# A change to a kernel

A Trainium2 kernel in raw Bass. Each change is traced through the code before it is run; then its result is given, and at the end why.

## The inputs

From the reference program:

~~~python
kernel_name = 'mk_seq_postln_d1_jaxref_r4_c9e7ab'
_drawn_inputs = setup_inputs
def setup_inputs(seed: int=0):
    np.random.seed(seed)
    _w = jnp.asarray
    def _L0_attn_setup():
        import jax, jax.numpy as jnp
        import numpy as np
        B, T, D_MODEL, D_STATE = (8, 512, 256, 64)
        key = jax.random.key(seed)
        ks = jax.random.split(key, 11)
        def lecun(k, shape):
            fan_in = shape[0]
            return jax.random.normal(k, shape, jnp.float32) / jnp.sqrt(jnp.float32(fan_in))
        return {'x': jax.random.normal(ks[0], (B, T, D_MODEL), jnp.float32), 'W_in': lecun(ks[1], (D_MODEL, D_STATE)), 'b_in': jnp.zeros((D_STATE,), jnp.float32), 'W_gate': lecun(ks[2], (D_MODEL, D_MODEL)), 'b_gate': jnp.zeros((D_MODEL,), jnp.float32), 'A': lecun(ks[3], (D_STATE, D_STATE)), 'Bm': lecun(ks[4], (D_STATE, D_STATE)), 'C': lecun(ks[5], (D_MODEL, D_STATE)), 'D': lecun(ks[6], (D_MODEL, D_STATE)), 'W_out': lecun(ks[7], (D_MODEL, D_MODEL)), 'b_out': jnp.zeros((D_MODEL,), jnp.float32)}
    _L0_attn_in = _L0_attn_setup()
    def _L0_ffn_setup():
        import jax, jax.numpy as jnp
        import numpy as np
        def _binarize(w):
            alpha = jax.lax.stop_gradient(jnp.mean(jnp.abs(w), axis=1, keepdims=True))
            bw = alpha * jnp.sign(w)
            return w + jax.lax.stop_gradient(bw - w)
        key = jax.random.key(seed)
        k1, k2, k3, k4, k5 = jax.random.split(key, 5)
        D, H = (256, 1024)
        x = jax.random.normal(k1, (64, 196, D), dtype=jnp.float32)
        w1 = jax.random.normal(k2, (H, D), dtype=jnp.float32) * 0.02
        b1 = jax.random.normal(k3, (H,), dtype=jnp.float32) * 0.02
        w2 = jax.random.normal(k4, (D, H), dtype=jnp.float32) * 0.02
        b2 = jax.random.normal(k5, (D,), dtype=jnp.float32) * 0.02
        return {'x': x, 'w1': w1, 'b1': b1, 'w2': w2, 'b2': b2}
    _L0_ffn_in = _L0_ffn_setup()
    _d = {'L0_attn_x': _L0_attn_in['x'], 'L0_attn_W_in': _L0_attn_in['W_in'], 'L0_attn_b_in': _L0_attn_in['b_in'], 'L0_attn_W_gate': _L0_attn_in['W_gate'], 'L0_attn_b_gate': _L0_attn_in['b_gate'], 'L0_attn_A': _L0_attn_in['A'], 'L0_attn_Bm': _L0_attn_in['Bm'], 'L0_attn_C': _L0_attn_in['C'], 'L0_attn_D': _L0_attn_in['D'], 'L0_attn_W_out': _L0_attn_in['W_out'], 'L0_attn_b_out': _L0_attn_in['b_out'], 'L0_ffn_w1': _L0_ffn_in['w1'], 'L0_ffn_b1': _L0_ffn_in['b1'], 'L0_ffn_w2': _L0_ffn_in['w2'], 'L0_ffn_b2': _L0_ffn_in['b2']}
    _x0 = _d['L0_attn_x']
    _d['L0_attn_x'] = jax.random.normal(jax.random.fold_in(jax.random.key(seed), 1), (2, 4096, 256), dtype=_x0.dtype)
    del _x0
    return _d
def setup_inputs(seed=0):
    import zlib
    import numpy as np
    out = dict(_drawn_inputs(seed))
    spreads = {'L0_attn_b_in': (0.0, 0.52), 'L0_attn_b_gate': (0.0, 0.727), 'L0_attn_b_out': (0.0, 0.1)}
    factors = {'L0_ffn_b1': 8.0, 'L0_ffn_b2': 2.923}
    for name, (base, spread) in spreads.items():
        noise = np.random.default_rng([zlib.crc32(name.encode()), seed]).standard_normal(out[name].shape)
        drawn = base * np.exp(spread * noise) if base else spread * noise
        out[name] = jnp.asarray(drawn.astype(out[name].dtype))
    for name, factor in factors.items():
        out[name] = (out[name] * factor).astype(out[name].dtype)
    return out
~~~

## The kernel

This version passes the check below. Parts that the changes do not touch are left out, as marked.

~~~python
from contextlib import ExitStack
import concourse.bass as bass
from concourse import mybir
F32 = mybir.dt.float32
F16 = mybir.dt.float16
F32R = mybir.dt.float32r
I32 = mybir.dt.int32
ALU = mybir.AluOpType
ACT = mybir.ActivationFunctionType
AX = mybir.AxisListType
P = 128
STEPS = 4
RING = 3
WARM = 40
LN_EPS = 1e-5
GUESS_TOLERANCE = 2.0 ** -18
X_SCALE = 1024.0
TOP = 2.0 ** 14
EXPONENT_BITS = 0x7F800000
def gated_rnn_ffn(nc, x, W_in, b_in, W_gate, b_gate, A, Bm, C, D, W_out, b_out, w1, b1, w2, b2, out):
    BATCH, T, DM = x.shape
    NS = A.shape[0]
    H = w1.shape[0]
    KD = DM // P
    HC = H // P
    CHUNKS = P // BATCH
    L = T // CHUNKS
    NB = L // STEPS
    N = STEPS * P
    T0 = L - WARM
    B0 = T0 // STEPS
    LATE = 5
    GATED = NB - LATE
    PREP = 10
    assert NS == 64 and KD == 2 and L % STEPS == 0 and T0 % STEPS == 0 and N == 512 and HC == 8
    assert (NB - 1 - B0) % RING == 0 and GATED == NB - B0 + 1
    x_rows = x.rearrange("b (c s) d -> (b c) s d", s=L)
    out_rows = out.rearrange("b (c s) d -> (b c) s d", s=L)
    with ExitStack() as ctx:
        def sb(name, shape, dt=F32):
            return ctx.enter_context(nc.sbuf_tensor(name, shape, dt))
        def sem(name):
            return ctx.enter_context(nc.semaphore(name))
# ... lines 44 to 67 left out
        with nc.sbuf_tensor("neg_w1", [P, HC, DM], F16) as neg_w1, nc.sbuf_tensor("x_load", [P, STEPS, DM], F32) as x_load:
# ... lines 69 to 78 left out
        bank = [ctx.enter_context(nc.psum_tensor(f"bank{i}", [P, N], F32)) for i in range(8)]
# ... lines 80 to 85 left out
        s_x0 = [sem(f"first_step_in{i}") for i in range(STEPS)]
        s_xin = [sem(f"x_block_in{i}") for i in range(RING)]
        s_const = sem("constants_ready")
        s_ident = sem("identity_steps")
# ... lines 90 to 148 left out
        s_st = sem("out_stored")
        def xrow_buf(slot):
            return gT[:, slot].rearrange("p k n -> p (k n)").rearrange("p (s d) -> p s d", d=DM)
        def rows_of(buf, n):
            return buf[:, n].rearrange("p k n -> p (k n)").rearrange("p (s d) -> p s d", d=DM)
        x1T = xT[:, :, :, :].rearrange("p b k n -> p b (k n)").bitcast(F16).rearrange(
            "p b (h s k r) -> p b h s k r", h=2, s=STEPS, k=KD)
        STAGED = 4
# ... lines 157 to 177 left out
        def apart(eng):
            eng.wait_ge(s_const, 3)
        block = ctx.enter_context(nc.Block())
        @block.sync
        def _(sp):
            for s in range(STEPS):
                sp.dma_start(xrow_buf(0)[:, s, :], x_rows[:, T0 + s, :]).then_inc(s_x0[s], 16)
            for o in range(1, RING):
                sp.dma_start(xrow_buf(o), x_rows[:, T0 + o * STEPS:T0 + (o + 1) * STEPS, :]).then_inc(s_xin[o], 16)
            with sp.Fori(0, (NB - 1 - B0) // RING - 1) as i:
                for q in range(RING):
                    sp.wait_ge(s_xt, i * (RING * STEPS) + (q + 1) * STEPS)
                    sp.dma_start(xrow_buf(q), x_rows[:, bass.ds(i * (RING * STEPS) + (T0 + (RING + q) * STEPS), STEPS), :]
                                 ).then_inc(s_xin[q], 16)
            for o in range(NB - B0 - 1, NB):
                block_o = (B0 + o) % NB
                sp.wait_ge(s_xt, (o - RING + 1) * STEPS)
                sp.dma_start(xrow_buf(o % RING), x_rows[:, block_o * STEPS:(block_o + 1) * STEPS, :]
                             ).then_inc(s_xin[o % RING], 16)
            sp.dma_start(w1_stage, w1.rearrange("(p j) d -> p j d", j=HC)).then_inc(s_w12, 16)
            sp.dma_start(w2_stage, w2.rearrange("(k p) h -> p k h", p=P)).then_inc(s_w12, 16)
# ... lines 199 to 216 left out
        def _(pool):
# ... lines 218 to 233 left out
            def align(n, steps):
                for step in steps:
                    apart(pool)
                    pool.wait_ge(s_shift, n * STEPS + step)
                    pool.tensor_copy(hu[0:NS, bass.ds(n * STEPS + step, 1), :],
                                     hu[0:NS, bass.ds(n * STEPS + step + 1, 1), :]).then_inc(s_shift, 1)
            def mix(n):
                for m in range(KD):
                    apart(pool)
                    pool.wait_ge(s_t, n * KD + m + 1)
                    pool.tensor_tensor(gT[:, n, m, :], gT[:, n, m, :], xT[:, n, m, :], ALU.subtract).then_inc(s_ys, 1)
            def add_bias(n):
                apart(pool)
                pool.wait_ge(s_xl, n * 16 + 16)
                pool.tensor_tensor(x1_rows[:, :, :], x_load[:, :, :],
                                   half_b_out[:, None, :].broadcast_to([P, STEPS, DM]), ALU.add).then_inc(s_xb, 1)
            def residual(n):
                apart(pool)
                pool.wait_ge(s_x1, n * 2 + 2)
                pool.tensor_tensor(rows_of(gT, n), x1_rows[:, :, :],
                                   b2_row[:, None, :].broadcast_to([P, STEPS, DM]), ALU.add).then_inc(s_x1b, 1)
            def second_sum(n):
                apart(pool)
                pool.wait_ge(s_fin, n * 2 + 2)
                pool.wait_ge(s_x1b, n + 1)
                pool.tensor_tensor(rows_of(gT, n), fin[:, :, :], rows_of(gT, n), ALU.add).then_inc(s_r2, 1)
            def first_rstd(n, pair):
                apart(pool)
                pool.wait_ge(s_v1, n * 2 + pair + 1)
                pool.tensor_tensor(rstd[:, 0, 2 * pair:2 * pair + 2], rstd[:, 0, 2 * pair:2 * pair + 2],
                                   neg_half[:, 0:2], ALU.pow).then_inc(s_rs1, 1)
            def second_rstd(n):
                apart(pool)
                pool.wait_ge(s_v2, n + 1)
                pool.tensor_tensor(rstd[:, 1, :], rstd[:, 1, :], neg_half[:, :], ALU.pow).then_inc(s_rs2, 1)
            def iteration(n, stage_y, stage_a, final, align_next=True):
                if stage_y:
                    mix(n + 2)
                if final:
                    second_sum(n - 1)
                if stage_y and align_next:
                    align(n + 3, range(STEPS - 1))
                if stage_a:
                    first_rstd(n + 1, 0)
                if stage_y and align_next:
                    align(n + 3, (STEPS - 1,))
                if stage_a:
# ... lines 281 to 299 left out
            add_bias(1)
            iteration(0, True, True, False)
            with pool.Fori(1, NB - 3) as i:
                iteration(i, True, True, True)
            iteration(NB - 3, True, True, True, align_next=False)
            iteration(NB - 2, False, True, True)
            iteration(NB - 1, False, False, True)
            pool.wait_ge(s_fin, NB * 2 - 1)
            pool.wait_ge(s_x1b, NB)
# ... lines 309 to 315 left out
        def _(act):
# ... lines 317 to 325 left out
            with act.Fori(B0, NB) as j:
                for s in range(STEPS):
                    act.wait_ge(s_scan, j * STEPS + (s + 1 - T0))
                    nc.scalar.activation(hu[0:NS, bass.ds(j * STEPS + s + 1, 1), :],
                                         bank[6 + s % 2][0:NS, None, 0:P], ACT.Tanh).then_inc(s_h, 1)
            def gate(j, m):
                act.wait_ge(s_gmm, j * KD + m + 1)
                nc.scalar.activation(gT[:, j, m, :], bank[m][:, :], ACT.Sigmoid,
                                     bias=b_gate_col[:, m:m + 1]).then_inc(s_g, 1)
            def sweep1_block(j, second, first):
                for s in range(STEPS):
                    act.wait_ge(s_scan, j * STEPS + (WARM + s + 1))
                    nc.scalar.activation(hu[0:NS, bass.ds(j * STEPS + s + 1, 1), :],
                                         bank[6 + s % 2][0:NS, None, 0:P], ACT.Tanh).then_inc(s_h, 1)
                    if s == 0 and second is not None:
                        gate(second, 1)
                    if s == 2 and first is not None:
                        gate(first, 0)
            act.wait_ge(s_wb, 32)
            with act.Fori(0, B0 - 1) as j:
                sweep1_block(j, None, None)
            sweep1_block(B0 - 1, None, 0)
            with act.Fori(B0, NB) as j:
                sweep1_block(j, j - B0, j - (B0 - 1))
            gate(GATED - 1, 1)
            act.wait_ge(s_sgn, 2)
            for n in (GATED, GATED + 1):
                for m in range(KD):
                    gate(n, m)
            act.wait_ge(s_flag, 1)
            differ = act.value_load(flag_i[0:1, 0:1], min_val=0, max_val=NS)
            with act.If(differ):
                with act.Fori(0, CHUNKS) as r:
                    with act.Fori(0, L // 2) as j:
                        for s in range(2):
                            act.wait_ge(s_rscan, r * L + j * 2 + s + 1)
                            nc.scalar.activation(hu[0:NS, bass.ds(j * 2 + s + 1, 1), :],
                                                 bank[6 + s][0:NS, None, 0:P], ACT.Tanh).then_inc(s_rh, 1)
            def ys_high(n, m, first=False):
                act.wait_ge(s_ys, n * KD + m + 1)
                if m == 0 and not first:
                    act.wait_ge(s_omm, n * 2)
                nc.scalar.activation(ys_hi[:, m, :], gT[:, n, m, :], ACT.Copy).then_inc(s_yhi, 1)
            def x1_hi(n, pair):
                act.wait_ge(s_x1t, n * 2 + pair + 1)
                nc.scalar.activation(
                    x1T[:, n, 0, 2 * pair:2 * pair + 2].rearrange("p s k r -> p (s k r)"),
                    bank[6 + pair][:, :], ACT.Copy, scale=X_SCALE).then_inc(s_xhi, 1)
            def iteration(n, stage_y, stage_a, first=False):
                for c in range(HC):
                    act.wait_ge(s_f1, n * HC + c + 1)
                    if not (first and c < 2):
                        act.wait_ge(s_hlo, n * HC + c - 1)
                    nc.scalar.activation(g32[:, c % 2, :], bank[4 + c % 2][:, :], ACT.Gelu, bias=b1_col[:, c:c + 1],
                                         scale=alpha1[:, c:c + 1]).then_inc(s_gelu, 1)
                    act.wait_ge(s_gelu, n * HC + c + 1)
                    if not (first and c < 3):
                        act.wait_ge(s_f2, n * HC + c - 2 if c >= 3 else n * HC + (-1, 0, 0)[c])
                    nc.scalar.activation(hid[:, c % 3, 0, :], g32[:, c % 2, :], ACT.Copy,
                                         scale=hid_scale[:, 0:1]).then_inc(s_hhi, 1)
                    if stage_y and c == 2:
                        for m in range(KD):
                            ys_high(n + 2, m)
                    if stage_a and c in (5, 6):
                        x1_hi(n + 1, c - 5)
            for n in range(GATED + 2, NB):
                for m in range(KD):
                    gate(n, m)
                if n == GATED + 2:
                    for m in range(KD):
                        ys_high(0, m, first=True)
            for pair in range(2):
                x1_hi(0, pair)
            nc.scalar.activation(small[0:1, 29:30], ident[0:1, 0:1], ACT.Gelu)
            for m in range(KD):
                ys_high(1, m)
            act.wait_ge(s_scale, 1)
            iteration(0, True, True, first=True)
            with act.Fori(1, NB - 2) as i:
                iteration(i, True, True)
            iteration(NB - 2, False, True)
            iteration(NB - 1, False, False)
        @block.tensor
        def _(pe):
            def transpose_step(o, s, slot, wait_bank=True):
                if wait_bank:
                    pe.wait_ge(s_xtr, o * STEPS - STEPS + s + 1)
                for k in range(KD):
                    done = nc.tensor.transpose(bank[s][:, k * P:(k + 1) * P],
                                               xrow_buf(slot)[:, s, k * P:(k + 1) * P], ident[:, :])
                done.then_inc(s_xt, 1)
            def u_part(o, j, half, k, wait_bank=True):
                if k == 0:
                    pe.wait_ge(s_xtr, o * STEPS + 2 * half + 2)
                    if wait_bank:
                        pe.wait_ge(s_u, o * 2 - 2 + half + 1)
                done = nc.tensor.matmul(bank[4 + half][:, 0:N // 2], w_in[:, k, :],
                                        xT[:, j, k, half * (N // 2):(half + 1) * (N // 2)],
                                        start=(k == 0), stop=(k == KD - 1))
                if k == KD - 1:
                    done.then_inc(s_umm, 1)
            def scan_step(t, parity, done_sem):
                nc.tensor.matmul(bank[6 + parity][0:NS, 0:P], w_rec[:, :], hu[:, t, :],
                                 start=True, stop=True).then_inc(done_sem, 1)
            def arrived(o):
                return 16 * (o // RING + (1 if o % RING else 0))
            def feed(s, o, j, slot, slot2, loads2):
                if s == 0:
                    for tile in range(1, STEPS):
                        transpose_step(o, tile, slot)
                if s == 1:
                    u_part(o, j, 0, 0)
                if s == 2:
                    u_part(o, j, 0, 1)
                    u_part(o, j, 1, 0)
                if s == 3:
                    u_part(o, j, 1, 1)
                    if slot2 is not None:
                        pe.wait_ge(s_xin[slot2], loads2)
                        transpose_step(o + 1, 0, slot2)
            def keep_warm(products):
                for i in range(products):
                    nc.tensor.matmul(bank[7][:, 0:P], hu[0:NS, 0, :], hu[0:NS, 0, :], start=True, stop=True)
            pe.wait_ge(s_h0, 1)
            keep_warm(6)
            pe.wait_ge(s_const, 2)
            for half in range(2):
                for s in (2 * half, 2 * half + 1):
                    pe.wait_ge(s_x0[s], 16)
                    transpose_step(0, s, 0, wait_bank=False)
                    keep_warm(1)
                keep_warm(1)
                if half == 0:
                    pe.wait_ge(s_win, 16)
                    pe.wait_ge(s_h0, 2)
                for k in range(KD):
                    u_part(0, B0, half, k, wait_bank=False)
            pe.wait_ge(s_xin[1], arrived(1))
            transpose_step(1, 0, 1)
            pe.wait_ge(s_wrec, 32)
            def sweep0_block(o, q, nxt, loads2):
                j = o + B0
                for s in range(STEPS):
                    pe.wait_ge(s_u, o * 2 + s // 2 + 1)
                    pe.wait_ge(s_h, o * STEPS + s + 1)
                    scan_step(j * STEPS + s, s % 2, s_scan)
                    feed(s, o + 1, nxt, (q + 1) % RING, (q + 2) % RING, loads2)
            with pe.Fori(0, (NB - 1 - B0) // RING) as i:
                for q in range(RING):
                    sweep0_block(i * RING + q, q, i * RING + (q + 1 + B0), i * 16 + arrived(q + 2))
            sweep0_block(NB - 1 - B0, (NB - 1 - B0) % RING, 0, arrived(NB - 1 - B0 + 2))
            def gate_product(j, m, k, first=False):
                if k == 0 and not first:
                    pe.wait_ge(s_g, j * KD - KD + m + 1)
                done = nc.tensor.matmul(bank[m][:, :], w_gate[:, k, m * P:(m + 1) * P], xT[:, j, k, :],
                                        start=(k == 0), stop=(k == KD - 1))
                if k == KD - 1:
                    done.then_inc(s_gmm, 1)
            def gate_block(j):
                for m in range(KD):
                    for k in range(KD):
                        gate_product(j, m, k)
            pe.wait_ge(s_guess, 1)
            def sweep1_step(j, s):
                pe.wait_ge(s_h, j * STEPS + (1 + WARM + s))
                scan_step(j * STEPS + s, s % 2, s_scan)
            for j in range(B0 - 1):
                o = NB - B0 + 1 + j
                for s in range(STEPS):
                    pe.wait_ge(s_u, (o - 1) * 2 + s // 2 + 1)
                    sweep1_step(j, s)
                    feed(s, o, j + 1, o % RING, (o + 1) % RING if o + 1 < NB else None, arrived(o + 1))
            pe.wait_ge(s_wb, 32)
            for s in range(STEPS):
                pe.wait_ge(s_u, (NB - 1) * 2 + s // 2 + 1)
                sweep1_step(B0 - 1, s)
                gate_product(0, s // 2, s % 2, first=True)
            def gated_block(j, beside=None):
                for s in range(STEPS):
                    sweep1_step(j, s)
                    gate_product(j - (B0 - 1), s // 2, s % 2)
                    if beside is not None:
                        beside(s)
            def prepare_signs(s):
                if s == 0:
                    pe.wait_ge(s_sgn, 2)
                    for k in range(KD):
                        for j in range(HC):
                            done = nc.tensor.transpose(bank[2 + k][:, :].bitcast(F16)[:, j * P:(j + 1) * P],
                                                       w1_sgn[:, j, k * P:(k + 1) * P], ident16[:, :])
                        done.then_inc(s_wtp, 1)
                if s == 1:
                    for j in range(HC):
                        for k in range(KD):
                            at = (j % 4) * DM + k * P
                            done = nc.tensor.transpose(bank[4 + j // 4][:, :].bitcast(F16)[:, at:at + P],
                                                       w2_sgn[:, k, :].rearrange("p (q j) -> p q j", j=HC)[:, :, j],
                                                       ident16[:, :])
                        if j % 4 == 3:
                            done.then_inc(s_wtp, 1)
            def prepare_rows(s):
                if s == 0:
                    pe.wait_ge(s_wc, 96)
                    pe.wait_ge(s_wt, 1)
                    for k in range(KD):
                        done = nc.tensor.transpose(bank[2][:, k * P:(k + 1) * P], cd_stage[:, k, :], ident[:, :])
                    done.then_inc(s_cdp, 1)
                    pe.wait_ge(s_dg, 2)
                    pe.wait_ge(s_wt, 2)
                    for k in range(KD):
                        done = nc.tensor.matmul(bank[3][:, k * P:(k + 1) * P], ones, diag[:, k, :], start=True, stop=True)
                    done.then_inc(s_a2p, 1)
                    pe.wait_ge(s_prep, 4)
                    pe.wait_ge(s_wt, 3)
                    nc.tensor.transpose(bank[4][0:1, 0:P], bound_max, ident[:, :]).then_inc(s_mt, 1)
                if s == 2:
                    pe.wait_ge(s_m1, 1)
                    pe.wait_ge(s_wt, 4)
                    nc.tensor.matmul(bank[5][:, 0:1], ones[0:1, :], bound_all, start=True,
                                     stop=True).then_inc(s_mb, 1)
            with pe.Fori(B0, PREP) as j:
                gated_block(j)
            gated_block(PREP, prepare_signs)
            gated_block(PREP + 1, prepare_rows)
            with pe.Fori(PREP + 2, NB) as j:
                gated_block(j)
            gate_block(GATED)
            pe.wait_ge(s_cmp, 3)
            nc.tensor.matmul(bank[6][0:1, 0:1], gap_flag, ones[0:NS, 0:1], start=True, stop=True).then_inc(s_cnt, 1)
            gate_block(GATED + 1)
            pe.wait_ge(s_flag, 1)
            differ = pe.value_load(flag_i[0:1, 0:1], min_val=0, max_val=NS)
            with pe.If(differ):
                with pe.Fori(0, CHUNKS) as r:
                    with pe.Fori(0, L // 2) as j:
                        for s in range(2):
                            pe.wait_ge(s_rh, r * (L + 1) + j * 2 + s + 1)
                            scan_step(j * 2 + s, s, s_rscan)
            def y_products(n, first=False):
                pe.wait_ge(s_shift, n * STEPS + STEPS)
                for m in range(KD):
                    if not first:
                        pe.wait_ge(s_t, n * KD - KD + m + 1)
                    nc.tensor.matmul(bank[2 + m][:, :], cd_t[:, m * P:(m + 1) * P],
                                     hu[:, bass.ds(n * STEPS, STEPS), :].rearrange("p s r -> p (s r)"),
                                     start=True, stop=True).then_inc(s_ymm, 1)
            def out_products(n, pair, first=False):
                pe.wait_ge(s_ylo, n * KD + KD)
                if not first:
                    pe.wait_ge(s_xlo, n * 2 - 1 + pair)
                for e in range(2):
                    tile = 2 * pair + e
                    rows = slice(tile * P, (tile + 1) * P)
                    parts = [(ys, w, k) for k in range(KD)
                             for ys, w in ((ys_hi[:, k, rows], w_out_hi), (ys_hi[:, k, rows], w_out_lo),
                                           (ys_lo[:, k, rows], w_out_hi))]
                    for i, (ys, w, k) in enumerate(parts):
                        done = nc.tensor.matmul(bank[6 + pair][:, e * DM:(e + 1) * DM], ys, w[:, k, :],
                                                start=(i == 0), stop=(i == len(parts) - 1))
                done.then_inc(s_omm, 1)
            def x1_transposes(n, pair):
                pe.wait_ge(s_x1, n * 2 + pair + 1)
                for e in range(2):
                    for k in range(KD):
                        at = (e * KD + k) * P
                        done = nc.tensor.transpose(bank[6 + pair][:, at:at + P],
                                                   x1_rows[:, 2 * pair + e, k * P:(k + 1) * P], ident[:, :])
                done.then_inc(s_x1t, 1)
            def hidden(n, c, first=False):
                if c == 0:
                    pe.wait_ge(s_xlo, n * 2 + 2)
                if not (first and c < 2):
                    pe.wait_ge(s_gelu, n * HC + c - 1)
                for k in range(KD):
                    for part in range(2):
                        done = nc.tensor.matmul(bank[4 + c % 2][:, :], w1s[:, k, c * P:(c + 1) * P],
                                                x1T[:, n, part, :, k, :],
                                                start=(k == 0 and part == 0), stop=(k == KD - 1 and part == 1))
                done.then_inc(s_f1, 1)
            def ffn_out(n, c, first=False):
                pe.wait_ge(s_hlo, n * HC + c + 1)
                for tile in range(STEPS):
                    if c == 0 and not first and tile % 2 == 0:
                        pe.wait_ge(s_fin, n * 2 - 1 + tile // 2)
                    for part in range(2):
                        done = nc.tensor.matmul(bank[tile // 2][:, tile % 2 * DM:(tile % 2 + 1) * DM],
                                                hid[:, c % 3, part, tile * P:(tile + 1) * P],
                                                w2s[:, c, :], start=(c == 0 and part == 0 and tile % 2 == 0),
                                                stop=(c == HC - 1 and part == 1 and tile % 2 == 1))
                done.then_inc(s_f2, 1)
            def iteration(n, stage_y, stage_a, first=False):
                for c in range(HC):
                    hidden(n, c, first)
                    if c == 0:
                        if stage_y and not first:
                            y_products(n + 2)
                        if not first:
                            ffn_out(n - 1, HC - 1)
                    if stage_a and c in (1, 2):
                        out_products(n + 1, c - 1)
                    if c >= 2:
                        ffn_out(n, c - 2, first)
                    if stage_a and c in (5, 6):
                        x1_transposes(n + 1, c - 5)
                ffn_out(n, HC - 2)
            pe.wait_ge(s_wsplit, 2)
            y_products(0, first=True)
            gate_block(GATED + 2)
            gate_block(GATED + 3)
            for pair in range(2):
                out_products(0, pair, first=True)
            y_products(1)
            gate_block(GATED + 4)
            for pair in range(2):
                x1_transposes(0, pair)
            y_products(2)
            pe.wait_ge(s_wt, 4)
            pe.wait_ge(s_scale, 1)
            iteration(0, True, True, first=True)
            with pe.Fori(1, NB - 2) as i:
                iteration(i, True, True)
            iteration(NB - 2, False, True)
            iteration(NB - 1, False, False)
            ffn_out(NB - 1, HC - 1)
        @block.vector
        def _(dve):
            def x_out(o, j, s):
                dve.wait_ge(s_xt, o * STEPS + s + 1)
                nc.vector.tensor_copy(xT[:, j, :, s * P:(s + 1) * P],
                                      bank[s][:, 0:DM].rearrange("p (k r) -> p k r", k=KD)).then_inc(s_xtr, 1)
            def u_out(o, j, half):
                dve.wait_ge(s_umm, o * 2 + half + 1)
                nc.vector.tensor_scalar(
                    hu[NS:P, bass.ds(j * STEPS + half * 2, 2), :],
                    bank[4 + half][NS:P, 0:N // 2].rearrange("p (s r) -> p s r", r=P),
                    b_in_col[NS:P, :], None, ALU.add).then_inc(s_u, 1)
            x_out(0, B0, 0)
            x_out(0, B0, 1)
            dve.wait_ge(s_bin, 16)
            u_out(0, B0, 0)
            x_out(0, B0, 2)
            x_out(0, B0, 3)
            u_out(0, B0, 1)
            def take(o, j):
                for s in range(STEPS):
                    x_out(o, j, s)
                for half in range(2):
                    u_out(o, j, half)
            with dve.Fori(0, (NB - 1 - B0) // RING) as i:
                for q in range(1, RING + 1):
                    take(i * RING + q, i * RING + (B0 + q))
            take(NB - B0, 0)
            dve.wait_ge(s_h, 1 + WARM)
            nc.vector.tensor_copy(guess, end_state).then_inc(s_guess, 1)
            for j in range(1, B0):
                take(NB - B0 + j, j)
            dve.wait_ge(s_w12, 32)
            nc.vector.tensor_scalar(neg_w1[:, :, :], w1_stage, 0.0, None, ALU.is_lt)
            nc.vector.tensor_scalar(neg_w2, w2_stage, 0.0, None, ALU.is_lt)
            nc.vector.tensor_reduce(alpha1[:, :], w1_stage, AX.X, ALU.add, apply_absolute_value=True)
            nc.vector.tensor_reduce(alpha2[:, :], w2_stage, AX.X, ALU.add, apply_absolute_value=True).then_inc(s_prep, 1)
            dve.wait_ge(s_prep, 1)
            nc.vector.scalar_tensor_tensor(out=w1_sgn, in0=w1_stage, scalar=0.0, in1=neg_w1[:, :, :], op0=ALU.is_gt,
                                           op1=ALU.subtract).then_inc(s_sgn, 1)
            nc.vector.scalar_tensor_tensor(out=w2_sgn, in0=w2_stage, scalar=0.0, in1=neg_w2, op0=ALU.is_gt,
                                           op1=ALU.subtract).then_inc(s_sgn, 1)
            dve.wait_ge(s_wc, 96)
            nc.vector.tensor_copy(w_out_hi[:, :, :], w_out_stage).then_inc(s_wsplit, 1)
            dve.wait_ge(s_wsplit, 1)
            nc.vector.tensor_tensor(w_out_lo[:, :, :], w_out_stage, w_out_hi[:, :, :].bitcast(F32),
                                    ALU.subtract).then_inc(s_wsplit, 1)
            dve.wait_ge(s_wsplit, 2)
            nc.vector.memset(ones, 1.0)
            dve.wait_ge(s_const, 3)
            for k in range(KD):
                nc.vector.tensor_scalar(diag[:, k, :], ident[:, :], alpha2[:, k:k + 1], 1.0 / H, ALU.mult,
                                        ALU.mult).then_inc(s_dg, 1)
            nc.vector.scalar_tensor_tensor(out=abs_b1, in0=b1_col[:, :], scalar=-1.0, in1=b1_col[:, :], op0=ALU.mult,
                                           op1=ALU.max).then_inc(s_prep, 1)
            dve.wait_ge(s_prep, 2)
            nc.vector.tensor_tensor(bound, alpha1[:, :], abs_b1, ALU.add).then_inc(s_prep, 1)
            dve.wait_ge(s_prep, 3)
            nc.vector.tensor_reduce(bound_max, bound, AX.X, ALU.max).then_inc(s_prep, 1)
            nc.vector.tensor_scalar(alpha1[:, :], alpha1[:, :], 1.0 / (DM * X_SCALE), None, ALU.mult).then_inc(s_prep, 1)
            def keep_x(j):
                dve.wait_ge(s_g, j * KD + KD)
                nc.vector.scalar_tensor_tensor(
                    out=xT[:, j].rearrange("p k n -> p (k n)"), in0=gT[:, j].rearrange("p k n -> p (k n)"),
                    scalar=-1.0, in1=xT[:, j].rearrange("p k n -> p (k n)"), op0=ALU.add,
                    op1=ALU.mult).then_inc(s_gx, 1)
            with dve.Fori(0, PREP - B0) as j:
                keep_x(j)
            for w in range(4):
                dve.wait_ge(s_wtp, w + 1)
                src = bank[2 + w][:, :].bitcast(F16)
                if w < 2:
                    nc.vector.tensor_copy(w1s[:, w, :], src).then_inc(s_wt, 1)
                else:
                    nc.vector.tensor_copy(w2s[:, (w - 2) * 4:(w - 1) * 4, :].rearrange("p j d -> p (j d)"),
                                          src).then_inc(s_wt, 1)
            nc.vector.tensor_scalar(half_b_out[:, :], half_b_out[:, :], 0.5, None, ALU.mult).then_inc(s_hb, 1)
            dve.wait_ge(s_cdp, 1)
            nc.vector.tensor_copy(cd_t[:, :], bank[2][:, 0:DM]).then_inc(s_cd, 1)
            dve.wait_ge(s_mt, 1)
            nc.vector.tensor_reduce(bound_all, bank[4][0:1, 0:P], AX.X, ALU.max).then_inc(s_m1, 1)
            dve.wait_ge(s_mb, 1)
            nc.vector.tensor_scalar(bound_pow, bank[5][:, 0:1], 2.0 ** -100, None, ALU.max).then_inc(s_prep, 1)
            dve.wait_ge(s_prep, 6)
            nc.vector.tensor_single_scalar(bound_pow.bitcast(I32), bound_pow.bitcast(I32), EXPONENT_BITS,
                                           ALU.bitwise_and).then_inc(s_prep, 1)
            dve.wait_ge(s_prep, 7)
            nc.vector.tensor_scalar(inv_scale, bound_pow, 1.0 / TOP, None, ALU.mult).then_inc(s_prep, 1)
            dve.wait_ge(s_prep, 8)
            nc.vector.reciprocal(hid_scale, inv_scale).then_inc(s_prep, 1)
            dve.wait_ge(s_a2p, 1)
            nc.vector.tensor_scalar(alpha2_row[:, :], bank[3][:, 0:DM], inv_scale, None, ALU.mult).then_inc(s_a2, 1)
            with dve.Fori(PREP - B0, GATED - 1) as j:
                keep_x(j)
            dve.wait_ge(s_h, 1 + WARM + L)
            nc.vector.tensor_tensor(gap, end_state, guess, ALU.subtract).then_inc(s_cmp, 1)
            dve.wait_ge(s_cmp, 1)
            nc.vector.tensor_reduce(gap_max, gap, AX.XY, ALU.max, apply_absolute_value=True).then_inc(s_cmp, 1)
            dve.wait_ge(s_cmp, 2)
            nc.vector.tensor_scalar(gap_flag, gap_max, GUESS_TOLERANCE, None, ALU.is_gt).then_inc(s_cmp, 1)
            dve.wait_ge(s_cnt, 1)
            nc.vector.tensor_copy(flag_i[:, :], bank[6][0:1, 0:1]).then_inc(s_flag, 1)
            dve.wait_ge(s_flag, 1)
            differ = dve.value_load(flag_i[0:1, 0:1], min_val=0, max_val=NS)
            with dve.If(differ):
                nc.vector.tensor_copy(guess, end_state).then_inc(s_rh, 1)
                with dve.Fori(1, CHUNKS) as r:
                    dve.wait_ge(s_rh, r * (L + 1))
                    nc.vector.tensor_copy(guess, end_state).then_inc(s_rh, 1)
                dve.wait_ge(s_rh, CHUNKS * (L + 1))
            nc.vector.tensor_copy(small[:, 31:32], inv_scale).then_inc(s_done, 1)
            nc.vector.tensor_copy(small[:, 30:31], inv_scale).then_inc(s_scale, 1)
            def gate_y(n, m):
                dve.wait_ge(s_ymm, n * KD + m + 1)
                nc.vector.tensor_tensor(gT[:, n, m, :], bank[2 + m][:, :], gT[:, n, m, :], ALU.mult).then_inc(s_t, 1)
            def ys_low(n, m):
                dve.wait_ge(s_yhi, n * KD + m + 1)
                dve.wait_ge(s_xb, n + 1)
                nc.vector.tensor_tensor(ys_lo[:, m, :], gT[:, n, m, :], ys_hi[:, m, :].bitcast(F32),
                                        ALU.subtract).then_inc(s_ylo, 1)
            PER = 9
            def first_sum(n, pair):
                dve.wait_ge(s_omm, n * 2 + pair + 1)
                dve.wait_ge(s_xb, n + 1)
                for e in range(2):
                    t = 2 * pair + e
                    done = nc.vector.scalar_tensor_tensor(out=x1_rows[:, t, :], in0=x1_rows[:, t, :], scalar=2.0,
                                                          in1=bank[6 + pair][:, e * DM:(e + 1) * DM], op0=ALU.mult,
                                                          op1=ALU.add)
                done.then_inc(s_ln, 1)
            def spread(which, rows, tiles):
                for t in tiles:
                    done = nc.vector.bn_stats(stats[:, which, t, :], rows[:, t, :])
                done.then_inc(s_ln, 1)
            def mean_and_variance(which, tiles):
                for t in tiles:
                    done = nc.vector.bn_aggr(moments[:, which, t, :], stats[:, which, t, :])
                done.then_inc(s_ln, 1)
            def add_eps(which, tiles, done_sem):
                lo, hi = tiles[0], tiles[-1] + 1
                nc.vector.tensor_scalar(rstd[:, which, lo:hi], moments[:, which, lo:hi, 1], LN_EPS, None,
                                        ALU.add).then_inc(done_sem, 1)
            def normalise(which, rows, tiles, done_sem):
                for t in tiles:
                    done = nc.vector.tensor_scalar(rows[:, t, :], rows[:, t, :], moments[:, which, t, 0:1],
                                                   rstd[:, which, t:t + 1], ALU.subtract, ALU.mult)
                done.then_inc(done_sem, 1)
            PAIRS = ((0, 1), (2, 3))
            ALL = (0, 1, 2, 3)
            def first_norm(n, pair):
                dve.wait_ge(s_rs1, n * 2 + pair + 1)
                normalise(0, x1_rows, PAIRS[pair], s_x1)
            def second_norm(n):
                dve.wait_ge(s_rs2, n + 1)
                normalise(1, rows_of(gT, n), ALL, s_or)
            def x1_lo(n, pair):
                dve.wait_ge(s_xhi, n * 2 + pair + 1)
                nc.vector.scalar_tensor_tensor(
                    out=x1T[:, n, 1, 2 * pair:2 * pair + 2].rearrange("p s k r -> p (s k r)"),
                    in0=bank[6 + pair][:, :], scalar=X_SCALE,
                    in1=x1T[:, n, 0, 2 * pair:2 * pair + 2].rearrange("p s k r -> p (s k r)"),
                    op0=ALU.mult, op1=ALU.subtract).then_inc(s_xlo, 1)
            def hidden_lo(n, c):
                dve.wait_ge(s_hhi, n * HC + c + 1)
                nc.vector.scalar_tensor_tensor(out=hid[:, c % 3, 1, :], in0=g32[:, c % 2, :],
                                               scalar=hid_scale[:, 0:1], in1=hid[:, c % 3, 0, :], op0=ALU.mult,
                                               op1=ALU.subtract).then_inc(s_hlo, 1)
            def pair_sums(pair):
                return nc.vector.tensor_tensor(fin[:, 2 * pair:2 * pair + 2, :],
                                               bank[pair][:, :].rearrange("p (e d) -> p e d", d=DM),
                                               alpha2_row[:, None, :].broadcast_to([P, 2, DM]), ALU.mult)
            def ffn_scale(n):
                dve.wait_ge(s_f2, n * HC + HC)
                for pair in range(2):
                    pair_sums(pair).then_inc(s_fin, 1)
            def iteration(n, stage_y, stage_a, final, store, base, kept=()):
                link = base
                rows2 = rows_of(gT, n - 1) if final else None
                if store:
                    second_norm(n - 2)
# ... lines 830 to 899 left out
                hidden_lo(n, 7)
                return link
            def align(n):
                for step in range(n * STEPS, (n + 1) * STEPS):
                    if step > 0:
                        dve.wait_ge(s_shift, step)
                    nc.vector.tensor_copy(hu[0:NS, step, :], hu[0:NS, step + 1, :]).then_inc(s_shift, 1)
# ... lines 907 to 932 left out
            dve.wait_ge(s_x1, 2)
            nc.vector.tensor_tensor(rows_of(gT, 0), x1_rows[:, :, :], b2_row[:, None, :].broadcast_to([P, STEPS, DM]),
                                    ALU.add).then_inc(s_x1b, 1)
            for pair in range(2):
                x1_lo(0, pair)
            at = iteration(0, True, True, False, False, link, kept=(GATED + 2, GATED + 3))
            at = iteration(1, True, True, True, False, at, kept=(GATED + 4,))
            with dve.Fori(2, NB - 2) as i:
                iteration(i, True, True, True, True, i * PER + (at - 2 * PER))
            at = iteration(NB - 2, False, True, True, True, at + (NB - 4) * PER)
            at = iteration(NB - 1, False, False, True, True, at)
            second_norm(NB - 2)
            link = at
# ... lines 946 to 966 left out
_INS = ['L0_attn_x', 'L0_attn_W_in', 'L0_attn_b_in', 'L0_attn_W_gate', 'L0_attn_b_gate', 'L0_attn_A', 'L0_attn_Bm',
        'L0_attn_C', 'L0_attn_D', 'L0_attn_W_out', 'L0_attn_b_out', 'L0_ffn_w1', 'L0_ffn_b1', 'L0_ffn_w2', 'L0_ffn_b2']
def kernel(**inputs):
# ... lines 970 to 972 left out
    from concourse.bass_utils import run_bass_kernel_spmd as _run
    nc = _bacc.Bacc("TRN2", target_bir_lowering=False, num_devices=1)
    arrays, args = {}, []
    for name in _INS:
        a = _np.ascontiguousarray(inputs[name])
        arrays[f"in_{name}"] = a
        args.append(nc.dram_tensor(f"in_{name}", a.shape, _mybir.dt.from_np(a.dtype), kind="ExternalInput").ap())
    shape = arrays["in_L0_attn_x"].shape
    args.append(nc.dram_tensor("out_rows", shape, _mybir.dt.float32, kind="ExternalOutput").ap())
    gated_rnn_ffn(nc, *args)
    r = _run(nc, [arrays], core_ids=[0])
    return r.results[0]["out_rows"]
~~~

## The check

Each version is built for the chip and then run in the instruction-level simulator with its race detector on. The run must end, and the outputs must be finite and agree with the reference within bounds. A version can fail by a data race, a semaphore race, a deadlock, NaN or inf, wrong values, a read of memory that it has not written, or a refusal by the build. The simulator fills memory that was never written with NaN and refuses most reads of bytes that still belong to an earlier tile.

## Change 1, to the kernel above

~~~diff
--- before.py
+++ after.py
@@ -429,20 +429,24 @@
                                  start=True, stop=True).then_inc(done_sem, 1)
             def arrived(o):
                 return 16 * (o // RING + (1 if o % RING else 0))
-            def feed(s, o, j, slot, slot2, loads2):
+            def feed(s, o, j, nxt=None, slot=None, slot2=None, loads2=0):
                 if s == 0:
-                    for tile in range(1, STEPS):
-                        transpose_step(o, tile, slot)
+                    u_part(o, j, 1, 1)
+                    if nxt is not None:
+                        transpose_step(o + 1, 2, slot)
+                if nxt is None:
+                    return
                 if s == 1:
-                    u_part(o, j, 0, 0)
+                    transpose_step(o + 1, 3, slot)
+                    u_part(o + 1, nxt, 0, 0)
                 if s == 2:
-                    u_part(o, j, 0, 1)
-                    u_part(o, j, 1, 0)
+                    u_part(o + 1, nxt, 0, 1)
                 if s == 3:
-                    u_part(o, j, 1, 1)
-                    if slot2 is not None:
+                    u_part(o + 1, nxt, 1, 0)
+                if s >= 2 and slot2 is not None:
+                    if s == 2:
                         pe.wait_ge(s_xin[slot2], loads2)
-                        transpose_step(o + 1, 0, slot2)
+                    transpose_step(o + 2, s - 2, slot2)
             def keep_warm(products):
                 for i in range(products):
                     nc.tensor.matmul(bank[7][:, 0:P], hu[0:NS, 0, :], hu[0:NS, 0, :], start=True, stop=True)
@@ -459,7 +463,8 @@
                     pe.wait_ge(s_win, 16)
                     pe.wait_ge(s_h0, 2)
                 for k in range(KD):
-                    u_part(0, B0, half, k, wait_bank=False)
+                    if half == 0 or k == 0:
+                        u_part(0, B0, half, k, wait_bank=False)
             pe.wait_ge(s_xin[1], arrived(1))
             transpose_step(1, 0, 1)
             pe.wait_ge(s_wrec, 32)
@@ -469,7 +474,7 @@
                     pe.wait_ge(s_u, o * 2 + s // 2 + 1)
                     pe.wait_ge(s_h, o * STEPS + s + 1)
                     scan_step(j * STEPS + s, s % 2, s_scan)
-                    feed(s, o + 1, nxt, (q + 1) % RING, (q + 2) % RING, loads2)
+                    feed(s, o, j, nxt, (q + 1) % RING, (q + 2) % RING, loads2)
             with pe.Fori(0, (NB - 1 - B0) // RING) as i:
                 for q in range(RING):
                     sweep0_block(i * RING + q, q, i * RING + (q + 1 + B0), i * 16 + arrived(q + 2))
@@ -494,11 +499,12 @@
                 for s in range(STEPS):
                     pe.wait_ge(s_u, (o - 1) * 2 + s // 2 + 1)
                     sweep1_step(j, s)
-                    feed(s, o, j + 1, o % RING, (o + 1) % RING if o + 1 < NB else None, arrived(o + 1))
+                    feed(s, o - 1, j, j + 1, o % RING, (o + 1) % RING if o + 1 < NB else None, arrived(o + 1))
             pe.wait_ge(s_wb, 32)
             for s in range(STEPS):
                 pe.wait_ge(s_u, (NB - 1) * 2 + s // 2 + 1)
                 sweep1_step(B0 - 1, s)
+                feed(s, NB - 1, B0 - 1)
                 gate_product(0, s // 2, s % 2, first=True)
             def gated_block(j, beside=None):
                 for s in range(STEPS):
@@ -659,26 +665,33 @@
                     hu[NS:P, bass.ds(j * STEPS + half * 2, 2), :],
                     bank[4 + half][NS:P, 0:N // 2].rearrange("p (s r) -> p s r", r=P),
                     b_in_col[NS:P, :], None, ALU.add).then_inc(s_u, 1)
-            x_out(0, B0, 0)
-            x_out(0, B0, 1)
+            def heads(o, j):
+                for s in range(2):
+                    x_out(o, j, s)
+            def rest(o, j, before):
+                u_out(o - 1, before, 1)
+                for s in range(2, STEPS):
+                    x_out(o, j, s)
+                u_out(o, j, 0)
+            heads(0, B0)
             dve.wait_ge(s_bin, 16)
             u_out(0, B0, 0)
-            x_out(0, B0, 2)
-            x_out(0, B0, 3)
-            u_out(0, B0, 1)
-            def take(o, j):
-                for s in range(STEPS):
-                    x_out(o, j, s)
-                for half in range(2):
-                    u_out(o, j, half)
+            for s in range(2, STEPS):
+                x_out(0, B0, s)
             with dve.Fori(0, (NB - 1 - B0) // RING) as i:
                 for q in range(1, RING + 1):
-                    take(i * RING + q, i * RING + (B0 + q))
-            take(NB - B0, 0)
+                    heads(i * RING + q, i * RING + (B0 + q))
+                    rest(i * RING + q, i * RING + (B0 + q), i * RING + (B0 + q - 1))
+            heads(NB - B0, 0)
+            rest(NB - B0, 0, NB - 1)
+            heads(NB - B0 + 1, 1)
             dve.wait_ge(s_h, 1 + WARM)
             nc.vector.tensor_copy(guess, end_state).then_inc(s_guess, 1)
             for j in range(1, B0):
-                take(NB - B0 + j, j)
+                rest(NB - B0 + j, j, j - 1)
+                if j + 1 < B0:
+                    heads(NB - B0 + j + 1, j + 1)
+            u_out(NB - 1, B0 - 1, 1)
             dve.wait_ge(s_w12, 32)
             nc.vector.tensor_scalar(neg_w1[:, :, :], w1_stage, 0.0, None, ALU.is_lt)
             nc.vector.tensor_scalar(neg_w2, w2_stage, 0.0, None, ALU.is_lt)
~~~

### Trace

**Step 1, the hunks.**
- Tensor queue, `feed`: the signature becomes `(s, o, j, nxt, slot, slot2, loads2)`. Transposes go to `bank[0..3]` (`s_xt`) and input products to `bank[4..5]` (`s_umm`). The last matmul (k 1) of the second half-product of block o moves into block o itself, tiles 2 and 3 of block o+1 into steps 0 and 1, and tiles 0 and 1 of block o+2 into steps 2 and 3.
- Tensor prologue: `u_part(0, B0, 1, 1)` is skipped.
- `sweep0_block`, the sweep-1 loop and the block B0-1 loop: `feed` is called with the new indices, and one call has no `nxt`.
- Vector queue: `take` is split into `heads` (tiles 0, 1) and `rest` (the previous block's second `u_out`, tiles 2, 3, first `u_out`). `heads(NB - B0 + 1, 1)` now stands ahead of the `guess` copy.

**Step 2, constants.** BATCH = 2 gives CHUNKS = 64, L = 4096/64 = 64, NB = 16, T0 = 24, B0 = 6. Sweep 0 runs o = 0..9 (blocks 6..15). Then o = 10 is block 0 and o = 15 is block 5. `pe.Fori(0, 3)` with q = 0..2 covers o = 0..8, and o = 9 is the separate call.

**Step 3, does the skipped product get issued?** The prologue issues (0, half 0, k 0), (0, half 0, k 1) and (0, half 1, k 0). At o = 0, step 0, `u_part(o, j, 1, 1)` issues the last and raises `s_umm` to 2. The Vector engine's `u_out` order is (0,0), (0,1), (1,0), (1,1), and the Tensor order of completed halves is the same. The accumulation in `bank[5]` is interrupted only by matmuls into banks 6 and 7 and transposes into banks 0 to 3, so no `first_mm` clears its bits. This part closes.

Up to block 13, each `feed` at block o issues (o+1, 2), (o+1, 3), (o+2, 0), (o+2, 1). So the feeds supply tiles 0 and 1 only from block 2 on, and tiles 2 and 3 from block 1 on. The prologue must supply block 0 whole and both heads of block 1. The prologue loop runs `transpose_step(0, s, 0, wait_bank=False)` for s = 0..3, followed by the unchanged line `transpose_step(1, 0, 1)` and then `pe.wait_ge(s_wrec, 32)`. Nothing issues (1, 1): the old `feed` did so through `for tile in range(1, STEPS)`, which was removed. The Tensor prologue is printed whole, so tile (1, 1) is missing.

**Step 5, first trip of the counts.** `s_xt` after each transpose: block 0 → 4, (1,0) → 5, (1,2) → 6, (1,3) → 7, (2,0) → 8, (2,1) → 9.
`x_out` waits `s_xt >= o * STEPS + s + 1`:
- x_out(1,0): 5, met by (1,0).
- x_out(1,1): 6, met by (1,2). It reads `bank[1]`, which still holds block 0's tile 1. That is written memory, so no NaN; the value is wrong.
- x_out(1,2): 7 and x_out(1,3): 8, met by (1,3) and (2,0). Their own banks are already filled.

The Tensor side goes on: `u_part(1, 7, 0, 0)` needs `s_xtr` 6, and `u_part(1, 7, 1, 0)` at step 3 needs 8, which x_out(1,3) gives after (2,0) at step 2. So block 0 of the sweep does not stop.

**Step 6, does the shift cause a race on a bank?** A transpose waits `s_xtr >= o * STEPS - STEPS + s + 1`: (2,1) waits for 6, the completion of x_out(1,1), which read `bank[1]`. For every tile after (1,1), the `x_out` wait is now one increment later than its own tile needs. The waits are stricter, not looser. The loads in the sync queue wait on `s_xt` as well (slot 0 at 4, slot 1 at 8), so lateness makes them stricter too. All `s_xt` increments come from one Tensor queue, whose matmuls complete in program order according to the Trainium skill's tensor engine page. No race here.

**Step 7, middle trip.** At o = 1, counts are (2,2) → 10, (2,3) → 11, (3,0) → 12, (3,1) → 13. `u_part(2, 8, 0, 0)` at step 1 needs `s_xtr` 10, so x_out(2,1), which waits for 10: met by (2,2). `u_part(2, 8, 1, 0)` at step 3 needs 12, so x_out(2,3), which waits for 12: met by (3,0) at step 2. The pattern repeats with one tile of slack consumed, so sweep 0 runs.

The loads also keep up: tile (3,0) needs `s_xin[0]` at 16, and block 3's load waits only for `s_xt` 4. The last sync load, o = 15, waits for 52, which is (13,0) under the shifted count.

**Step 8, end of sweep 0.** At o = 9: step 0 issues (10,2), step 1 issues (10,3), step 2 issues (11,0), step 3 issues (11,1). Complete blocks 0..10 would be 44 increments. With one missing it is 43, and the two heads of block 11 make 45.

The Vector queue after its loop runs `heads(NB - B0, 0)`, `rest(NB - B0, 0, NB - 1)` and `heads(NB - B0 + 1, 1)`. For o = 10, x_out(10,3) waits for 44, met by (11,0); `u_part(10, 0, 1, 0)` at step 3 needs `s_xtr` 44, so that also passes.

For o = 11, x_out(11,0) waits for 45, met by (11,1). x_out(11,1) waits for 11*4 + 1 + 1 = 46. The 46th transpose is (11,2), issued by `feed` at sweep 1, j = 0, step 0.

The Tensor queue reaches that only after `pe.wait_ge(s_guess, 1)`. `s_guess` is raised by `nc.vector.tensor_copy(guess, end_state).then_inc(s_guess, 1)`, which stands in the Vector queue behind x_out(11,1). Vector waits for Tensor, and Tensor waits for Vector: a cycle.

**Step 9, can anything else raise `s_xt`?** Among the printed lines only `done.then_inc(s_xt, 1)` in `transpose_step` does. The left-out lines hold setup and parts of other queues; no printed caller needs an `s_xt` increment there. The count before the cycle depends on no timing.

**Step 10, the remaining places.** Even past that point the total would be 63 while x_out(15,3) waits for 64, so the queue would stop again. With (1,1) present, `heads(11, 1)` would need 46 and get (11,1) as the 46th, so the new placement before the `guess` copy is consistent apart from the missing tile. In the B0-1 loop, `feed(s, NB - 1, B0 - 1)` issues only `u_part(15, 5, 1, 1)` and returns. The final `u_out(NB - 1, B0 - 1, 1)` takes it, and step 2's `s_u` 32 follows.

**Step 11, weighing.** The stale `bank[1]` read makes block 7's second tile wrong, but no output is stored before sweep 1 and its gating. The cycle at `s_guess` is met on every schedule before any result can be compared. The forecast is a hang: Tensor at `s_guess`, Vector at `s_xt` 46 with the count at 45.

Verdict before the run: it deadlocks (chance of passing: 2 in 100).

### Result

The version deadlocked.

~~~text
DeadlockException: Deadlock detected!
simulate(): machine quiescent with 17 timeline(s) still parked — deadlock:
  core 0 I-108: parked on SemWait { wait: SyncWait { sync_type: semaphore, id: 116, ant_name: Some("x_transposed"), wait_mode: sem_ge_imm, wait_value: Some(48), wait_reg: None }, receive_overhead_ns: 0 }
  core 0 I-1505: parked on SemWait { wait: SyncWait { sync_type: semaphore, id: 122, ant_name: Some("guess_set"), wait_mode: sem_ge_imm, wait_value: Some(1), wait_reg: None }, receive_overhead_ns: 12 }
  core 0 I-190: parked on SemWait { wait: SyncWait { sync_type: semaphore, id: 131, ant_name: Some("states_final"), wait_mode: sem_ge_imm, wait_value: Some(1), wait_reg: None }, receive_overhead_ns: 8 }
  core 0 I-2986: parked on SemWait { wait: SyncWait { sync_type: semaphore, id: 116, ant_name: Some("x_transposed"), wait_mode: sem_ge_imm, wait_value: Some(46), wait_reg: None }, receive_overhead_ns: 7 }
[cut]
~~~

## Trying a fix

Steps 4 and 8 of the trace already found this. In the message `x_transposed` 46 is the Vector queue at x_out(11, 1), and `guess_set` 1 is the Tensor queue. The sync load of o = 14 waits for 48. The prologue must issue tile (1, 1).

~~~diff
--- before.py
+++ after.py
@@ -468,4 +468,5 @@
             pe.wait_ge(s_xin[1], arrived(1))
             transpose_step(1, 0, 1)
+            transpose_step(1, 1, 1)
             pe.wait_ge(s_wrec, 32)
             def sweep0_block(o, q, nxt, loads2):
~~~

The added tile waits for `s_xtr` 2, which heads(0, B0) gives, and the load behind it is covered by the `s_xin[1]` wait. The count is 46 after (11, 1), so the Vector queue reaches the `guess` copy. The total becomes 64, as x_out(15, 3) needs. Slots, load counts and bank waits match on recount up to block 15. What remains is a left-out line that leans on the old order. Chance of passing: 90 in 100.

The patched version passed the check.

The patched version passed the check, so the counts close at `s_guess` and at the end of both sweeps; it was not run on a chip. The patch cures the fault: it issues the missing tile, adds no wait beyond the one inside `transpose_step`, and gives up no part of the change. The printed lines show no other place to mend. The pass brought out nothing against the left-out lines that the forecast named as a risk.

## Why change 1 failed

The deciding rule is in the code: a wait needs its increments, and none outside the cycle exists. The Trainium skill's page on hangs lists unsatisfiable semaphore waits as a cause, so a chip would hang too (not run). Before the change, the loop `for tile in range(1, STEPS)` in `feed` issued tiles 1 to 3 of block 1 at block 0, so the prologue needed to supply only that block's tile 0.

The trace in hindsight. Step 4 found the missing tile and step 8 turned it into the cycle; these two decide the case, and both hold. Step 9 describes left-out lines as "setup and parts of other queues", which is a guess; the results are consistent with it. The stale `bank[1]` read of step 5 and the later stop at 64 in step 10 follow from the same omission. The message shows neither; the patched version has neither, since (1, 1) is now issued. Step 10's remark that the early `heads` placement is otherwise consistent is supported by the pass.

To carry over. When a software pipeline is shifted so that a loop body supplies pieces further ahead, list every (block, tile) that prologue and body now issue, and compare the semaphore total with the consumer's wait at each point where the producer also waits for the consumer, and at the end. Check too that the increment which meets a wait comes from the tile that the consumer then reads: a later tile can meet the count while the tile that is read is missing.
